# A change to a kernel

A Trainium2 kernel in raw Bass for eight cores. Each change is traced through the code before it is run; then its result is given, and at the end why.

## The inputs

From the reference program:

~~~python
kernel_name = 'mk_adaln_d1_jaxref_2048_075c8a'
~~~

The reference program's inputs, by name, type and shape, before any split over the cores:

~~~text
L0_attn_x: float32 [4, 2048, 2048]
L0_attn_wq: float32 [2048, 2048]
L0_attn_wk: float32 [2048, 2048]
L0_attn_wv: float32 [2048, 2048]
L0_attn_wo: float32 [2048, 2048]
L0_ffn_w1: float32 [8192, 2048]
L0_ffn_w2: float32 [8192, 2048]
L0_ffn_w3: float32 [2048, 8192]
L0_c: float32 [4, 2048]
L0_wmod: float32 [2048, 12288]
~~~

## The kernel

This version passes the check below. Parts that the changes do not touch are left out, as marked.

~~~python
import math
from contextlib import ExitStack
import numpy as np
import concourse.bass as bass
import concourse.mybir as mybir
from concourse.bass_utils import run_bass_kernel_spmd
F32 = mybir.dt.float32
BF16 = mybir.dt.bfloat16
AF = mybir.ActivationFunctionType
ALU = mybir.AluOpType
AX = mybir.AxisListType
B, T, D, NH, HD = 4, 2048, 2048, 16, 128
DFF = 8192
NKC = D // 128
NFC = DFF // 128
OWN = 1024
NTT = OWN // 128
SCALE_S = 1.0 / math.sqrt(HD)
MAGIC = 12582912.0
MODV = (2, 4, 3, 5)
TWO_PI = 2.0 * math.pi
CW1 = float(np.float32(TWO_PI))
CW2 = float(np.float32(np.float64(TWO_PI) - np.float64(np.float32(TWO_PI))))
CW3 = float(np.float64(TWO_PI) - np.float64(np.float32(TWO_PI)) - np.float64(CW2))
R2PI = float(np.float32(1.0 / TWO_PI))
PI_HALF = float(np.float32(math.pi / 2))
PI_HALF_LO = float(np.float64(math.pi / 2) - np.float64(np.float32(math.pi / 2)))
PI_F = float(np.float32(math.pi))
NU = NH * NTT
def unit_items(u):
    h, i = u // 8, u % 8
    if h < 12:
        g = h // 4 + 1
        p = [("K", h + 1, t) for t in range(4)] + [("Q", h + 1, t) for t in range(2)]
        p += [("V", g, 4 * (h % 4) + t) for t in range(4)]
        place = {0: (0, 1), 1: ("a", 2), 2: (3, "m0"), 3: ("a", 4),
                 4: (5, 6), 5: ("a", 7), 6: (8, "m1"), 7: ("a", 9)}[i]
    elif h < 15:
        p = [("K", h + 1, t) for t in range(4)] + [("Q", h + 1, t) for t in range(2)]
        place = {0: (0, None), 1: ("a", 1), 2: (2, "m0"), 3: ("a", None),
                 4: (3, None), 5: ("a", 4), 6: (5, "m1"), 7: ("a", None)}[i]
    else:
        p = []
        place = {0: (None, None), 1: ("a", None), 2: ("m0", None), 3: ("a", None),
                 4: (None, None), 5: ("a", None), 6: ("m1", None), 7: ("a", None)}[i]
    out = []
    for w in place:
        if w is None or (w == "a" and u < 3):
            out.append(None)
        elif w == "a":
            out.append(("AV", (u - 3) // 2, 0))
        elif w == "m0" or w == "m1":
            out.append(("M", 2 * h + (w == "m1"), 0))
        else:
            out.append(p[w])
    return out
ITEMS = []
for tg in range(4):
    ITEMS += [("V", 0, 4 * tg + t) for t in range(4)]
    ITEMS.append(("K", 0, tg))
    if tg < 2:
        ITEMS.append(("Q", 0, tg))
for u in range(NU):
    ITEMS += [it for it in unit_items(u) if it]
ITEMS.append(("AV", 63, 0))
INDEX = {it: n for n, it in enumerate(ITEMS)}
FREED = []
for n, it in enumerate(ITEMS):
    FREED.append(n // 2 + 1)
DONE = {it: n + 1 for it, n in INDEX.items()}
ROPE_ORDER = [n for n, it in enumerate(ITEMS) if it[0] in "KQ"]
ROPED = {ITEMS[n]: m for m, n in enumerate(ROPE_ORDER)}
PIECES = [("k", 0), ("q", 0)]
for h in range(NH):
    if h < 15:
        PIECES += [("k", h + 1), ("q", h + 1)]
    PIECES += [("m", 4 * h + j) for j in range(4)]
PIECE = {pc: n for n, pc in enumerate(PIECES)}
def piece_item(n):
    kind, i = PIECES[n]
    return {"k": ("K", i, 3), "q": ("Q", i, 1), "m": ("M", i // 2, 0)}[kind]
def piece_done(n):
    return DONE[piece_item(n)]
UNIT_OF = {it: u for u in range(NU) for it in unit_items(u) if it}
PIECES_AT = {u: [n for n in range(5, len(PIECES))
                 if UNIT_OF.get(piece_item(n - 5), -1) + 1 == u] for u in range(NU)}
NABS = 128
def build(nc):
    x_d = nc.dram_tensor("x", [T, D], F32, kind="ExternalInput").ap()
    cvec_d = nc.dram_tensor("cvec", [128, NKC], F32, kind="ExternalInput").ap()
    pos_d = nc.dram_tensor("pos", [1, T], F32, kind="ExternalInput").ap()
    wmc_d = nc.dram_tensor("wmc", [8, 128, NKC, 512], F32, kind="ExternalInput").ap()
    wmr_d = nc.dram_tensor("wmr", [D, 4 * D], F32, kind="ExternalInput").ap()
    wq_d = nc.dram_tensor("wq", [NH, 128, NKC, 128], F32, kind="ExternalInput").ap()
    wk_d = nc.dram_tensor("wk", [NH, 128, NKC, 128], F32, kind="ExternalInput").ap()
    wv_d = nc.dram_tensor("wv", [4, 128, NKC, 512], F32, kind="ExternalInput").ap()
    wo_d = nc.dram_tensor("wo", [4, 128, NKC, 512], F32, kind="ExternalInput").ap()
    w1_d = nc.dram_tensor("w1", [NFC, 128, NKC * 128], F32, kind="ExternalInput").ap()
    w2_d = nc.dram_tensor("w2", [NFC, 128, NKC * 128], F32, kind="ExternalInput").ap()
    w3_d = nc.dram_tensor("w3", [4 * 16, 128, 4 * 512], F32, kind="ExternalInput").ap()
    out_d = nc.dram_tensor("out", [OWN, D], F32, kind="ExternalOutput").ap()
    y_d = nc.dram_tensor("yspill", [NH, 128, OWN], BF16, kind="Internal").ap()
    x2_d = nc.dram_tensor("x2spill", [OWN, D], F32, kind="Internal").ap()
    row_d = nc.dram_tensor("modrow", [4, D], F32, kind="Internal").ap()
    eye_d = nc.inline_tensor(np.eye(128, dtype=np.float32), "eye").ap()
    r64 = np.arange(64, dtype=np.float32)
    fr = np.stack([r64, (r64 + 32) % 64, np.where(r64 < 32, 1.0, -1.0)], 1).astype(np.float32)
    fr_d = nc.inline_tensor(np.ascontiguousarray(fr), "frow").ap()
    base = (nc.sbuf_base + 31) & ~31
    def sb(name, shape, dtype, kb):
        return nc.alloc_sbuf_tensor_at(name, shape, dtype, offset=base + int(kb * 1024)).ap()
    idf = sb("idf", [128, 128], F32, 0)
    onf = sb("onf", [128, 128], F32, 0.5)
    idb = sb("idb", [128, 128], BF16, 1)
    smat = sb("smat", [128, NKC * 32], BF16, 1.25)
# ... lines 116 to 133 left out
    ksb = sb("ksb", [128, 2 * T], BF16, 69)
    qsb = sb("qsb", [128, 2 * OWN], BF16, 77)
    vsb = sb("vsb", [128, 2 * NKC * 512], BF16, 81)
    wvb = sb("wvb", [128, NKC * 512], BF16, 113)
    wrg = sb("wrg", [128, 5 * 2048], BF16, 129)
    pex = sb("pex", [128, 2 * 2048], BF16, 149)
    ptr = sb("ptr", [128, NKC * 512], BF16, 157)
    absr = sb("absr", [128, 4 * 1024], F32, 173)
    cosT = sb("cosT", [64, T], BF16, 189)
    sinT = sb("sinT", [64, T], BF16, 193)
# ... lines 144 to 155 left out
    rp = sb("rp", [64, 1024], F32, 93)
    ysb = sb("ysb", [128, NH * OWN], BF16, 5)
    wob = [sb("wo0", [128, NKC * 512], BF16, 113), sb("wo1", [128, NKC * 512], BF16, 81),
           sb("wo2", [128, NKC * 512], BF16, 37), sb("wo3", [128, NKC * 512], BF16, 53)]
    xres = sb("xres", [128, 2 * 2048], F32, 97)
# ... lines 161 to 165 left out
    sbb = sb("sbb", [128, 2048], F32, 173)
    hff = sb("hff", [128, NFC * OWN], BF16, 5)
    q12 = sb("q12", [128, NKC * OWN], BF16, 133)
    wld = sb("wld", [128, 4 * 1024], F32, 165)
    sqacc = sb("sqacc", [128, 1024], F32, 181)
# ... lines 171 to 183 left out
    PA = nc.alloc_psum_tensor("PA", [128, 2048], F32).ap()
    PB = nc.alloc_psum_tensor("PB", [128, 1024], F32).ap()
    PC = nc.alloc_psum_tensor("PC", [128, 1024], F32).ap()
    stack = ExitStack()
    def sem(name):
        return stack.enter_context(nc.semaphore(name))
    def sems(name, n):
        return [sem("%s%d" % (name, i)) for i in range(n)]
    ld_small, x_ld, mod_ld = sem("ld_small"), sems("x_ld", 4), sems("mod_ld", 4)
    wv_ld, wr_ld, abs_ld = sem("wv_ld"), sems("wr_ld", 5), sems("abs_ld", 4)
    wo_ld, row_st, y_st, y_ld = sems("wo_ld", 4), sem("row_st"), sems("y_st", 2), sem("y_ld")
    ga_ld, cs_ld, gb_ld = sem("ga_ld"), sem("cs_ld"), sem("gb_ld")
    xr_ld, x2_st = sems("xr_ld", 2), sems("x2_st", 2)
# ... lines 197 to 199 left out
    g_free = sems("g_free", 2)
    p_rot, p_kq, v_abs = sem("p_rot"), sem("p_kq"), sem("v_abs")
    v_max, v_bias, v_gate = sem("v_max"), sem("v_bias"), sem("v_gate")
    v_rec, v_norm, v_tc, v_row = sem("v_rec"), sem("v_norm"), sem("v_tc"), sem("v_row")
# ... lines 204 to 208 left out
    a_rope, a_silu, a_std, a_ln, a_exp = (
        sem("a_rope"), sem("a_silu"), sem("a_std"), sem("a_ln"), sem("a_exp"))
    a_abs, a_std2, a_h2, a_sq2 = sem("a_abs"), sem("a_std2"), sem("a_h2"), sem("a_sq2")
    a_rt, a_qm, a_q12, a_mg, a_su, a_sqh, a_bd = (
        sem("a_rt"), sem("a_qm"), sem("a_q12"), sem("a_mg"), sem("a_su"), sem("a_sqh"), sem("a_bd"))
    p_sb, p_sq, p_init = sem("p_sb"), sem("p_sq"), sem("p_init")
    pe_mod, pe_ln, pe_g, pe_s, pe_t = (
        sem("pe_mod"), sem("pe_ln"), sem("pe_g"), sem("pe_s"), sem("pe_t"))
    pe_ws, pe_wo, pe_qt, pe_du, pe_f, pe_bd = (
        sem("pe_ws"), sem("pe_wo"), sem("pe_qt"), sem("pe_du"), sem("pe_f"), sem("pe_bd"))
    pe_f2, pe_acc = sem("pe_f2"), sem("pe_acc")
    def part(t, i, n):
        return t[:, i * n:(i + 1) * n]
    G = [part(PC, 0, 512), part(PC, 1, 512)]
    TB = [part(PB, 0, 512).bitcast(BF16), part(PB, 1, 512).bitcast(BF16)]
    LNB = [part(PA, i, 512).bitcast(BF16) for i in range(4)] + TB
# ... lines 225 to 229 left out
    ACC = [part(PA, i, 512) for i in range(4)] + [part(PB, i, 512) for i in range(2)] + G
# ... lines 231 to 234 left out
    LAST_PROJ = DONE[("Q", 15, 1)]
    mxt, amx, ainv, s3, dd, ms, rs3, m3 = [part(tok8, i, 8) for i in range(8)]
    def freed_for(items):
        need = [0, 0]
        for it in items:
            n = INDEX[it]
            need[n % 2] = max(need[n % 2], FREED[n])
        return need
    def chunk(n):
        return flat[n // 128][(n % 128) * 131072:(n % 128 + 1) * 131072].rearrange(
            "(p n) -> p n", p=128)
    def ring_of(tau, hf):
        return 3 * tau + hf if tau < 128 else 384 + 2 * (tau - 128) + hf
    def sync_program(e):
        e.dma_start(out=cvec[:, 0:NKC], in_=cvec_d[:, :]).then_inc(ld_small, 16)
        e.dma_start(out=tab[:, 0:3], in_=fr_d[:, :]).then_inc(ld_small, 16)
        e.dma_start(out=idf[:, :], in_=eye_d[:, :]).then_inc(ld_small, 16)
        e.dma_start(out=rp[:, :],
                    in_=pos_d[0:1, 0:1024].broadcast_to((64, 1024))).then_inc(ld_small, 16)
        for t in range(4):
            e.dma_start(out=part(xrg, t, 2048),
                        in_=x_d[t * 128:(t + 1) * 128, :]).then_inc(x_ld[t], 16)
        e.wait_ge(v_rope, 12)
        e.dma_start(out=rp[:, :],
                    in_=pos_d[0:1, 1024:2048].broadcast_to((64, 1024))).then_inc(ld_small, 16)
        for t in range(4, 16):
            e.wait_ge(v_xh, t - 3)
            e.dma_start(out=part(xrg, t % 4, 2048),
                        in_=x_d[t * 128:(t + 1) * 128, :]).then_inc(x_ld[t % 4], 16)
        def load_abs(n):
            e.dma_start(out=part(absr, n % 4, 1024), in_=chunk(n)).then_inc(abs_ld[n % 4], 16)
        e.wait_ge(v_xh, 16)
        e.wait_ge(pe_ln, 32)
        for n in range(4):
            load_abs(n)
        for u in range(NU):
            for n in (2 * u + 4, 2 * u + 5):
                if n < 256:
                    e.wait_ge((a_abs, v_abs)[n % 2], (n - 4) // 2 + 1)
                    load_abs(n)
            p = (u - 4) // 2
            if u >= 4 and u % 2 == 0 and p < 60:
                n = INDEX[("AV", p, 0)]
                e.wait_ge(g_free[n % 2], FREED[n])
                e.dma_start(out=y_d[p // 4, :, (p % 4) * 256:(p % 4 + 1) * 256],
                            in_=part(yst, p % 2, 256)).then_inc(y_st[p % 2], 16)
            if u % 32 == 31:
                v = u // 32
                e.wait_ge(v_row, v + 1)
                for j in range(4):
                    e.dma_start(out=row_d[v:v + 1, j * 512:(j + 1) * 512],
                                in_=modacc[32 * j:32 * j + 1, :]).then_inc(row_st, 16)
            if u == 122:
                e.wait_ge(v_norm, 121)
                e.wait_ge(row_st, 64 * 3)
                e.dma_start(out=gab[:, :],
                            in_=row_d[0:1, :].broadcast_to((128, D))).then_inc(ga_ld, 16)
                e.wait_ge(pe_g, LAST_PROJ)
                e.wait_ge(y_st[0], 16 * 30)
                e.wait_ge(y_st[1], 16 * 30)
                e.dma_start(out=ysb[:, 0:15 * OWN].rearrange("p (h t) -> p h t", h=15),
                            in_=y_d[0:15, :, :].rearrange("h p t -> p h t")).then_inc(y_ld, 16)
        e.wait_ge(pe_g, DONE[("AV", 63, 0)])
        e.dma_start(out=part(xres, 0, 2048), in_=x_d[0:128, :]).then_inc(xr_ld[0], 16)
        e.wait_ge(a_abs, NABS)
        e.wait_ge(v_abs, NABS)
        e.dma_start(out=cbb[:, :], in_=row_d[1:2, :].broadcast_to((128, D))).then_inc(cs_ld, 16)
        e.dma_start(out=sbb[:, :], in_=row_d[2:3, :].broadcast_to((128, D))).then_inc(cs_ld, 16)
        e.dma_start(out=part(xres, 1, 2048), in_=x_d[128:256, :]).then_inc(xr_ld[1], 16)
        for tt in range(NTT):
            e.wait_ge(v_x2, 2 * tt + 2)
            e.dma_start(out=x2_d[tt * 128:(tt + 1) * 128, :],
                        in_=part(xres, tt % 2, 2048)).then_inc(x2_st[tt % 2], 16)
            if tt + 2 < NTT:
                e.wait_ge(x2_st[tt % 2], 16 * (tt // 2 + 1))
                e.wait_ge(a_h2, tt + 1)
                e.dma_start(out=part(xres, tt % 2, 2048),
                            in_=x_d[(tt + 2) * 128:(tt + 3) * 128, :]).then_inc(xr_ld[tt % 2], 16)
        def slot_free(n):
            m = n - 4
            if m < 0:
                e.wait_ge(v_cb, 8)
                e.wait_ge(p_sb, 8)
            elif m < 384 and m % 3 == 2:
                e.wait_ge(a_abs, NABS + m // 3 + 1)
            elif m < 384:
                e.wait_ge(v_t, 2 * (m // 3) + m % 3 + 1)
            else:
                e.wait_ge(v_t, 256 + m - 384 + 1)
        def load_tile(tau):
            src = (w1_d, w2_d)[tau % 2][tau // 2] if tau < 128 else w3_d[tau - 128]
            for hf in range(2):
                n = ring_of(tau, hf)
                slot_free(n)
                e.dma_start(out=part(wld, n % 4, 1024),
                            in_=part(src, hf, 1024)).then_inc(w_ld[n % 4], 16)
            if tau < 128:
                n = 3 * tau + 2
                slot_free(n)
                e.dma_start(out=part(wld, n % 4, 1024),
                            in_=chunk(256 + tau)).then_inc(w_ld[n % 4], 16)
# ... lines 336 to 340 left out
        def load_x2(m):
            dgq, tt = m // 8, m % 8
            e.dma_start(out=xo[tt][:, :],
                        in_=x2_d[tt * 128:(tt + 1) * 128, dgq * 512:(dgq + 1) * 512]).then_inc(
                x2_ld[tt], 16)
        def store_out(m):
            dgq, tt = m // 8, m % 8
            e.wait_ge(v_out, m + 1)
            e.dma_start(out=out_d[tt * 128:(tt + 1) * 128, dgq * 512:(dgq + 1) * 512],
                        in_=xo[tt][:, :]).then_inc(out_st[tt], 16)
        for j in range(64):
            load_tile(128 + j)
            if j == 4:
# ... lines 354 to 356 left out
                for m in range(8):
                    load_x2(m)
            if j % 16 == 4 and j > 16:
                for tt in range(8):
                    store_out(8 * (j // 16 - 1) + tt)
                for tt in range(8):
                    e.wait_ge(out_st[tt], 16 * (j // 16))
                    load_x2(8 * (j // 16) + tt)
        for tt in range(8):
            store_out(24 + tt)
        for tt in range(8):
            e.wait_ge(out_st[tt], 16 * 4)
    def gpsimd_program(e):
        for m in range(8):
            if m >= 4:
                e.wait_ge(pe_mod, m - 3)
            e.dma_start(out=part(mring, m % 4, NKC * 512),
                        in_=wmc_d[m].rearrange("p k n -> p (k n)")).then_inc(mod_ld[m % 4], 16)
        def load_piece(n):
            kind, i = PIECES[n]
            if n >= 5:
                e.wait_ge(pe_g, piece_done(n - 5))
            if kind == "m":
                v, kc = MODV[i // 16] - 2, i % 16
                src = wmr_d[kc * 128:(kc + 1) * 128, v * D:(v + 1) * D]
            else:
                src = (wk_d if kind == "k" else wq_d)[i].rearrange("p k n -> p (k n)")
            e.dma_start(out=part(wrg, n % 5, 2048), in_=src).then_inc(wr_ld[n % 5], 16)
        def load_wv(g):
            if g:
                e.wait_ge(pe_g, DONE[("V", g - 1, 15)])
            e.dma_start(out=wvb[:, :], in_=wv_d[g].rearrange("p k n -> p (k n)")).then_inc(wv_ld, 16)
        def load_wo(c):
            e.dma_start(out=wob[c][:, :],
                        in_=wo_d[c].rearrange("p k n -> p (k n)")).then_inc(wo_ld[c], 16)
        def rotate(kind, h, t):
            n = INDEX[(kind, h, t)]
            m = ROPED[(kind, h, t)]
            src = raw[m % 2]
            cs = slice(t * 512, (t + 1) * 512)
            dst = part(ksb, h % 2, T) if kind == "K" else part(qsb, h % 2, OWN)
            e.wait_ge(g_free[n % 2], FREED[n])
            if m:
                e.wait_ge(p_kq, m)
            e.tensor_tensor(out=rt2[0:32, :], in0=src[32:64, :], in1=sinT[32:64, cs],
                            op=ALU.mult).then_inc(p_rot)
            e.tensor_tensor(out=rt2[32:64, :], in0=src[0:32, :], in1=sinT[0:32, cs],
                            op=ALU.mult).then_inc(p_rot)
            e.wait_ge(p_rot, 3 * m + 2)
            e.tensor_tensor(out=src[0:64, :], in0=src[0:64, :], in1=cosT[:, cs],
                            op=ALU.mult).then_inc(p_rot)
            e.tensor_copy(out=dst[64:128, cs], in_=src[64:128, :])
            e.wait_ge(p_rot, 3 * m + 3)
            e.tensor_tensor(out=dst[0:64, cs], in0=src[0:64, :], in1=rt2[:, :],
                            op=ALU.add).then_inc(p_kq)
        load_wv(0)
        for n in range(5):
            load_piece(n)
        for tg in range(4):
            rotate("K", 0, tg)
            if tg < 2:
                rotate("Q", 0, tg)
        for u in range(NU):
            h = u // 8
            if u % 32 == 0 and h < 12:
                load_wv(h // 4 + 1)
            for n in PIECES_AT[u]:
                load_piece(n)
            if u == 104:
                e.wait_ge(pe_g, DONE[("AV", 47, 0)])
                load_wo(0)
                load_wo(1)
            for it in unit_items(u):
                if it and it[0] in "KQ":
                    rotate(*it)
        e.wait_ge(pe_g, LAST_PROJ)
        load_wo(2)
        load_wo(3)
        e.wait_ge(cs_ld, 32)
        for tt in range(NTT):
            e.wait_ge(v_cb, tt + 1)
            e.tensor_tensor(out=h2b[tt % 2][:, :], in0=h2b[tt % 2][:, :], in1=sbb[:, :],
                            op=ALU.add).then_inc(p_sb)
        e.wait_ge(v_q, NTT)
        e.memset(sqacc[:, :], 0.0).then_inc(p_init)
        e.wait_ge(p_init, 1)
        for f in range(NFC):
            e.wait_ge(a_sqh, f + 1)
            if f:
                e.wait_ge(p_sq, f)
            e.tensor_tensor(out=sqacc[:, :], in0=sqacc[:, :], in1=ubuf[:, :],
                            op=ALU.add).then_inc(p_sq)
    def vector_program(e):
        e.memset(cst[:, 0:1], 1e-5)
        e.memset(cst[:, 1:2], 1e-6)
        e.memset(cst[:, 2:3], MAGIC)
        e.memset(tab[:, 3:4], 10000.0)
        e.memset(onf[:, :], 1.0).then_inc(v_const)
        hl2 = hl.rearrange("p (k t) -> p k t", t=2)
        e.wait_ge(a_silu, 1)
        e.tensor_copy(out=hl2[:, :, 0], in_=cvec[:, NKC:2 * NKC]).then_inc(v_hl)
        e.wait_ge(v_hl, 1)
        e.tensor_tensor(out=hl2[:, :, 1], in0=cvec[:, NKC:2 * NKC], in1=hl2[:, :, 0],
                        op=ALU.subtract).then_inc(v_hl)
        e.tensor_copy(out=smat.rearrange("p (k t) -> p k t", t=32),
                      in_=hl2[:, :, 0:1].broadcast_to((128, NKC, 32))).then_inc(v_hl)
# ... lines 463 to 465 left out
        for q in range(4):
# ... lines 467 to 488 left out
            if tb == 0:
                e.tensor_scalar_add(out=rr[:, :], in0=rr[:, :], scalar1=PI_HALF).then_inc(v_rope)
                e.wait_ge(v_rope, n + 7)
                e.tensor_scalar_add(out=rr[:, :], in0=rr[:, :], scalar1=PI_HALF_LO).then_inc(v_rope)
            else:
                e.tensor_scalar(out=ra[:, :], in0=rr[:, :], scalar1=-PI_F, scalar2=CW1,
                                op0=ALU.is_lt, op1=ALU.mult).then_inc(v_rope)
# ... lines 496 to 505 left out
        def ln_evict(m):
            tg, kp = m // 8, m % 8
            e.wait_ge(pe_ln, m + 1)
            for kc in (2 * kp, 2 * kp + 1):
                e.tensor_scalar(out=h_sb[:, kc * T + tg * 512:kc * T + (tg + 1) * 512],
                                in0=part(LNB[m % 6], kc % 2, 512), scalar1=modc[:, kc:kc + 1],
                                scalar2=modc[:, 16 + kc:17 + kc], op0=ALU.mult,
                                op1=ALU.add).then_inc(v_ln)
# ... lines 514 to 551 left out
        def add_row(i):
            n, v = INDEX[("M", i, 0)], i // 8
            e.wait_ge(pe_g, n + 1)
            if i % 8 == 0:
                if v:
# ... lines 557 to 563 left out
            if i % 8 == 7:
                e.wait_ge(g_free[n % 2], FREED[n])
                if v == 0 or v == 3:
                    ng = 4 if v else 0
                    e.tensor_scalar(out=modt[:, :], in0=modacc[:, :], scalar1=0.0, scalar2=2.0,
                                    op0=ALU.is_ge, op1=ALU.mult).then_inc(v_gate)
# ... lines 570 to 576 left out
                                        scalar1=0.25).then_inc(v_gate)
                    e.wait_ge(v_gate, ng + 4)
                    e.tensor_tensor(out=modacc[:, :], in0=modacc[:, :], in1=modt[:, :],
                                    op=ALU.mult).then_inc(v_row)
                else:
                    e.tensor_scalar_add(out=modacc[:, :], in0=modacc[:, :],
                                        scalar1=1.0 if v == 1 else 0.0).then_inc(v_row)
        def unit_evict(it):
            if it and it[0] == "M":
                add_row(it[1])
        def copy_t(u):
            for hf in range(2):
                e.wait_ge(pe_t, 2 * u + hf + 1)
                e.tensor_copy(out=ptr4[:, 8 * hf:8 * hf + 8, u % 4 * 128:(u % 4 + 1) * 128],
                              in_=TB[hf].rearrange("p (k s) -> p k s", k=8)).then_inc(v_tc)
        def abs_sum(n):
            e.wait_ge(abs_ld[n % 4], 16 * (n // 4 + 1))
            e.tensor_reduce(out=accw[:, n:n + 1], in_=part(absr, n % 4, 1024), axis=AX.X,
                            op=ALU.add, apply_absolute_value=True).then_inc(v_abs)
        for u in range(NU):
            e.wait_ge(pe_s, u + 1)
            e.tensor_reduce(out=nm[:, u % 4:u % 4 + 1], in_=PA[:, :], axis=AX.X, op=ALU.max,
                            negate=True).then_inc(v_max)
            e.wait_ge(v_max, u + 1)
            e.tensor_scalar_mul(out=nm[:, 4 + u % 4:5 + u % 4], in0=nm[:, u % 4:u % 4 + 1],
                                scalar1=SCALE_S).then_inc(v_bias)
            if u:
                unit_evict(unit_items(u - 1)[1])
            abs_sum(2 * u + 1)
            e.wait_ge(a_exp, u + 1)
            e.reciprocal(out=lsum[:, 4 + u % 4:5 + u % 4],
                         in_=lsum[:, u % 4:u % 4 + 1]).then_inc(v_rec)
            e.wait_ge(v_rec, u + 1)
            e.tensor_scalar_mul(out=part(pex, u % 2, 2048), in0=part(pex, u % 2, 2048),
                                scalar1=lsum[:, 4 + u % 4:5 + u % 4]).then_inc(v_norm)
            if u:
                copy_t(u - 1)
            unit_evict(unit_items(u)[0])
        copy_t(NU - 1)
        e.wait_ge(a_abs, NABS)
        e.wait_ge(v_abs, NABS)
        e.tensor_reduce(out=wss[:, 0:2], in_=accw[:, 0:256].rearrange("p (w n) -> p w n", w=2),
                        axis=AX.X, op=ALU.add).then_inc(v_ws)
        def residual(tt):
            xt = part(xres, tt % 2, 2048)
            e.wait_ge(xr_ld[tt % 2], 16 * (tt // 2 + 1))
            for c in range(2):
                e.wait_ge(pe_wo, 4 * tt + 2 * c + 2)
                if tt or c:
                    e.wait_ge(v_x2, 2 * tt + c)
                e.tensor_tensor(out=atmp[:, :], in0=part(PA, c, 1024), in1=part(gab, c, 1024),
                                op=ALU.mult).then_inc(v_ev)
                e.wait_ge(v_ev, 2 * tt + c + 1)
                e.tensor_tensor(out=part(xt, c, 1024), in0=part(xt, c, 1024), in1=atmp[:, :],
                                op=ALU.add).then_inc(v_x2)
            e.wait_ge(v_x2, 2 * tt + 2)
            if tt:
                e.wait_ge(v_ag2, tt)
            for c in range(4):
                i = e.bn_stats(out=st[:, c * 6:(c + 1) * 6], in_=part(xt, c, 512))
            i.then_inc(v_bn2)
            e.wait_ge(v_bn2, tt + 1)
            e.bn_aggr(out=mv[:, 0:2], in_=st[:, :]).then_inc(v_ag2)
        def token_scale(tt):
            n = 6 * tt
            e.wait_ge(p_sb, tt + 1)
            e.tensor_reduce(out=tk[:, 1:2], in_=h2b[tt % 2][:, :], axis=AX.X, op=ALU.max,
                            apply_absolute_value=True).then_inc(v_mx2)
            if tt == 0:
# ... lines 646 to 665 left out
        def quantise(tt):
            e.wait_ge(a_qm, tt + 1)
            e.tensor_scalar_add(out=qtb[tt % 2][:, :], in0=h2b[tt % 2][:, :],
                                scalar1=-MAGIC).then_inc(v_q)
            e.wait_ge(v_tk, 6 * tt + 4)
            if tt:
                e.wait_ge(pe_du, tt)
            e.tensor_scalar_mul(out=dg1[:, :], in0=idf[:, :],
                                scalar1=d1c[:, tt:tt + 1]).then_inc(v_dg)
        def put_du(tt):
            e.wait_ge(pe_du, tt + 1)
            e.tensor_copy(out=part(du1, tt, 128), in_=G[1][:, 0:128]).then_inc(v_du)
# ... lines 678 to 702 left out
        def make_tern(tau):
            if 3 <= tau < 131:
                e.wait_ge(pe_f, 2 * (tau - 3) + 2)
            elif tau >= 131 and tau % 16 == 2:
                e.wait_ge(pe_acc, 8 * ((tau - 131) // 16 + 1))
            elif tau >= 131:
                e.wait_ge(pe_f2, 15 * ((tau - 131) // 16) + (tau - 131) % 16 + 1)
            tn = part(tern, tau % 3, 2048)
# ... lines 711 to 717 left out
        def gate_mult(f):
            e.wait_ge(pe_f, 4 * f + 4)
            e.wait_ge(a_su, f + 1)
            e.tensor_tensor(out=part(hff, f, OWN), in0=ubuf[:, :], in1=U2[f % 2],
                            op=ALU.mult).then_inc(v_h)
            e.wait_ge(v_h, f + 1)
            if f:
                e.wait_ge(v_mx, 2 * f)
                e.tensor_tensor(out=mxb[:, :], in0=mxb[:, :], in1=part(hff, f, OWN),
                                op=ALU.max).then_inc(v_mx)
            else:
                e.tensor_copy(out=mxb[:, :], in_=part(hff, 0, OWN)).then_inc(v_mx)
            e.wait_ge(v_mx, 2 * f + 1)
            e.scalar_tensor_tensor(out=mxb[:, :], in0=part(hff, f, OWN), scalar=-1.0,
                                   in1=mxb[:, :], op0=ALU.mult, op1=ALU.max).then_inc(v_mx)
        make_tern(0)
        make_tern(1)
        e.wait_ge(v_du, NTT)
        for f in range(NFC):
            if f:
                gate_mult(f - 1)
            if f == NFC - 1:
                e.wait_ge(a_abs, NABS + 128)
                e.tensor_reduce(out=wss[:, 2:3], in_=accw[:, 256:384], axis=AX.X,
                                op=ALU.add).then_inc(v_ws)
# ... lines 743 to 774 left out
        def quant3(k3):
            e.tensor_tensor(out=part(qt3, k3 % 2, 1024), in0=part(hff, k3, OWN), in1=sbc[:, :],
                            op=ALU.mult).then_inc(v_qt)
            e.wait_ge(v_qt, k3 + 1)
            e.tensor_scalar(out=part(hff, k3, OWN), in0=part(qt3, k3 % 2, 1024), scalar1=MAGIC,
                            scalar2=MAGIC, op0=ALU.add, op1=ALU.subtract).then_inc(v_q3)
        def out_scale():
            e.tensor_tensor(out=dd, in0=d2c[:, :], in1=d2c[:, :], op=ALU.mult).then_inc(v_bd)
            e.wait_ge(pe_bd, 3)
            e.wait_ge(v_bd, 8)
            e.scalar_tensor_tensor(out=ms, in0=PB[:, 0:8], scalar=1.0 / DFF, in1=dd, op0=ALU.mult,
                                   op1=ALU.mult).then_inc(v_bd)
        def out_scale2():
            e.wait_ge(a_bd, 1)
            e.reciprocal(out=rs3, in_=ms).then_inc(v_bd)
            e.wait_ge(v_bd, 10)
            e.tensor_tensor(out=m3, in0=mxt, in1=rs3, op=ALU.mult).then_inc(v_bd)
            e.wait_ge(v_bd, 11)
            e.tensor_scalar(out=m3, in0=m3, scalar1=1e-5, scalar2=1.0 / 127.0, op0=ALU.max,
                            op1=ALU.mult).then_inc(v_bd)
            e.wait_ge(v_bd, 12)
            e.tensor_scalar_mul(out=m3, in0=m3, scalar1=wsm[:, 2:3]).then_inc(v_bd)
            e.wait_ge(v_bd, 13)
            e.wait_ge(gb_ld, 16)
        def finish(m):
            dgq, tt = m // 8, m % 8
            e.wait_ge(pe_acc, m + 1)
            e.scalar_tensor_tensor(out=part(etmp, m % 2, 512), in0=ACC[tt], scalar=m3[:, tt:tt + 1],
                                   in1=part(gbb, dgq, 512), op0=ALU.mult,
                                   op1=ALU.mult).then_inc(v_acc)
            e.wait_ge(x2_ld[tt], 16 * (dgq + 1))
            e.wait_ge(v_acc, m + 1)
            e.tensor_tensor(out=xo[tt][:, :], in0=xo[tt][:, :], in1=part(etmp, m % 2, 512),
                            op=ALU.add).then_inc(v_out)
# ... lines 809 to 821 left out
    def scalar_program(e):
# ... lines 823 to 840 left out
        def ln_std(t):
            e.wait_ge(v_ag, t + 1)
            e.activation(out=mv[:, 2:3], in_=mv[:, 1:2], func=AF.Sqrt,
                         bias=cst[:, 0:1]).then_inc(a_std)
        def ln_evict(m):
            tg, kp = m // 8, m % 8
            e.wait_ge(pe_ln, m + 1)
            for kc in (2 * kp, 2 * kp + 1):
                e.activation(out=h_sb[:, kc * T + tg * 512:kc * T + (tg + 1) * 512],
                             in_=part(LNB[m % 6], kc % 2, 512), func=AF.Identity,
                             scale=modc[:, kc:kc + 1], bias=modc[:, 16 + kc:17 + kc]).then_inc(a_ln)
        def evict(it):
            if it is None or it[0] == "M":
                return
            n = INDEX[it]
            ps = G[n % 2]
            e.wait_ge(pe_g, n + 1)
            if it[0] in "KQ":
                m = ROPED[it]
                if m >= 2:
                    e.wait_ge(p_kq, m - 1)
                e.activation(out=raw[m % 2][:, :], in_=ps[:, :],
                             func=AF.Identity).then_inc(g_free[n % 2])
            elif it[0] == "V":
                _, g, t = it
                e.activation(out=part(part(vsb, g % 2, NKC * 512), t, 512), in_=ps[:, :],
                             func=AF.Identity).then_inc(g_free[n % 2])
            else:
                p = it[1]
                if p < 60:
                    if p >= 2:
                        e.wait_ge(y_st[p % 2], 16 * (p // 2))
                    dst = part(yst, p % 2, 256)
                else:
                    dst = part(part(ysb, 15, OWN), p - 60, 256)
                e.activation(out=dst, in_=ps[:, 0:256], func=AF.Identity).then_inc(g_free[n % 2])
        for t in range(4):
            ln_std(t)
        e.wait_ge(v_ca, 2)
        for kp in range(0, 8, 2):
            ln_evict(kp)
        for tg in range(4):
            for t in range(4):
                evict(("V", 0, 4 * tg + t))
                if tg < 3:
                    ln_std(4 * tg + 4 + t)
            if tg < 3:
                for kp in range(0, 8, 2):
                    ln_evict(8 * tg + 8 + kp)
            evict(("K", 0, tg))
            if tg < 2:
                evict(("Q", 0, tg))
        def abs_sum(n, buf, ld, cnt):
            e.wait_ge(ld, cnt)
            e.activation(out=buf, in_=buf, func=AF.Abs, accum_out=accw[:, n:n + 1]).then_inc(a_abs)
        for u in range(NU):
            if u:
                evict(unit_items(u - 1)[1])
            e.wait_ge(v_bias, u + 1)
            if u >= 2:
                e.wait_ge(pe_t, 2 * u - 2)
            e.activation(out=part(pex, u % 2, 2048), in_=PA[:, :], func=AF.Exp,
                         bias=nm[:, 4 + u % 4:5 + u % 4], scale=SCALE_S,
                         accum_out=lsum[:, u % 4:u % 4 + 1]).then_inc(a_exp)
            evict(unit_items(u)[0])
            n = 2 * u
            abs_sum(n, part(absr, n % 4, 1024), abs_ld[n % 4], 16 * (n // 4 + 1))
        evict(("AV", 63, 0))
        def norm2(tt):
            e.wait_ge(v_rs2, 2 * tt + 2)
            if tt >= 2:
                e.wait_ge(v_q, tt - 1)
            e.activation(out=h2b[tt % 2][:, :], in_=part(xres, tt % 2, 2048), func=AF.Identity,
                         scale=mv[:, 3:4], bias=tk[:, 0:1]).then_inc(a_h2)
        def square2(tt):
            e.wait_ge(p_sb, tt + 1)
            if tt >= 2:
                e.wait_ge(pe_qt, 2 * tt - 2)
            e.activation(out=qtb[tt % 2][:, :], in_=h2b[tt % 2][:, :], func=AF.Square,
                         accum_out=tk[:, 7:8]).then_inc(a_sq2)
            e.wait_ge(a_sq2, tt + 1)
            e.activation(out=tk[:, 2:3], in_=tk[:, 7:8], func=AF.Sqrt, scale=1.0 / D,
                         bias=cst[:, 1:2]).then_inc(a_rt)
        def scale2(tt):
            e.wait_ge(v_tk, 6 * tt + 6)
            e.activation(out=h2b[tt % 2][:, :], in_=h2b[tt % 2][:, :], func=AF.Identity,
                         scale=tk[:, 6:7], bias=cst[:, 2:3]).then_inc(a_qm)
        def copy_q(tt):
            for hf in range(2):
                e.wait_ge(pe_qt, 2 * tt + hf + 1)
                e.activation(out=q123[:, 8 * hf:8 * hf + 8, tt * 128:(tt + 1) * 128],
                             in_=TB[hf].rearrange("p (k s) -> p k s", k=8),
                             func=AF.Identity).then_inc(a_q12)
        for tt in range(NTT + 1):
            if tt:
# ... lines 936 to 947 left out
        def round_w(tau):
            col = tau % 2 if tau < 128 else 2
            if tau == 0:
                e.wait_ge(v_ws, 3)
            elif tau == 128:
                e.wait_ge(v_ws, 6)
            for hf in range(2):
# ... lines 955 to 959 left out
            if tau < 128:
                n = 3 * tau + 2
                abs_sum(256 + tau, part(wld, n % 4, 1024), w_ld[n % 4], 16 * (n // 4 + 1))
        def square_h(f):
            e.wait_ge(v_h, f + 1)
            e.activation(out=ubuf[:, :], in_=part(hff, f, OWN), func=AF.Square).then_inc(a_sqh)
        round_w(0)
        round_w(1)
# ... lines 968 to 981 left out
    def tensor_program(e):
# ... lines 983 to 1007 left out
        def bank_wait(n):
            if n >= 2:
                e.wait_ge(g_free[n % 2], FREED[n - 2])
        def project(kind, h, t):
            n = INDEX[(kind, h, t)]
            bank_wait(n)
            if kind == "V":
                if t == 0:
                    e.wait_ge(wv_ld, 16 * (h + 1))
                for kc in range(NKC):
                    i = e.matmul(G[n % 2], h_sb[:, kc * T + t * 128:kc * T + (t + 1) * 128],
                                 part(wvb, kc, 512), start=(kc == 0), stop=(kc == NKC - 1))
            else:
                pc = PIECE[(kind.lower(), h)]
                if t == 0:
                    e.wait_ge(wr_ld[pc % 5], 16 * (pc // 5 + 1))
                for kc in range(NKC):
                    i = e.matmul(G[n % 2], part(part(wrg, pc % 5, 2048), kc, 128),
                                 h_sb[:, kc * T + t * 512:kc * T + (t + 1) * 512],
                                 start=(kc == 0), stop=(kc == NKC - 1))
            i.then_inc(pe_g)
        def weigh_values(p):
            n, h = INDEX[("AV", p, 0)], p // 4
# ... lines 1031 to 1036 left out
            for kk in range(NKC):
                i = e.matmul(G[n % 2][:, 0:256],
                             vs[:, kk * 512 + (h % 4) * 128:kk * 512 + (h % 4 + 1) * 128],
                             ptr[:, kk * 512 + (p % 2) * 256:kk * 512 + (p % 2 + 1) * 256],
                             start=(kk == 0), stop=(kk == NKC - 1))
            i.then_inc(pe_g)
        def mod_rows(i):
            n = INDEX[("M", i, 0)]
            bank_wait(n)
            for r in range(2):
                pc = PIECE[("m", 2 * i + r)]
                kc = (2 * i + r) % 16
                e.wait_ge(wr_ld[pc % 5], 16 * (pc // 5 + 1))
                for j in range(4):
                    ins = e.matmul(G[n % 2][32 * j:32 * j + 32, :], part(smat, kc, 32),
                                   part(part(wrg, pc % 5, 2048), j, 512),
                                   start=(r == 0), stop=(r == 1))
            ins.then_inc(pe_g)
        def item(it):
            if it is None:
                return
            if it[0] == "AV":
                weigh_values(it[1])
            elif it[0] == "M":
                mod_rows(it[1])
            else:
                project(*it)
        def scores(u):
            h, i = u // 8, u % 8
            if i == 0:
                e.wait_ge(p_kq, 6 * (h + 1))
            if u:
                e.wait_ge(a_exp, u)
            for kb in range(4):
                ins = e.matmul(part(PA, kb, 512), part(part(qsb, h % 2, OWN), i, 128),
                               part(part(ksb, h % 2, T), kb, 512), start=True, stop=True)
            ins.then_inc(pe_s)
        def transpose_p(u):
            e.wait_ge(v_norm, u + 1)
            for hf in range(2):
                if u:
                    e.wait_ge(v_tc, 2 * u - 1 + hf)
                for j in range(8):
                    i = e.matmul(part(TB[hf], j, 128), part(part(pex, u % 2, 2048), 8 * hf + j, 128),
                                 idb[:, :], is_transpose=True)
                i.then_inc(pe_t)
        ln_transpose(0)
        for tg in range(4):
            e.wait_ge(a_ln, 8 * tg + 8)
            e.wait_ge(v_ln, 8 * tg + 8)
            for t in range(4):
                project("V", 0, 4 * tg + t)
            if tg < 3:
                ln_transpose(tg + 1)
            project("K", 0, tg)
            if tg < 2:
                project("Q", 0, tg)
        for u in range(NU):
            scores(u)
            item(unit_items(u)[0])
            if u:
                transpose_p(u - 1)
            item(unit_items(u)[1])
        transpose_p(NU - 1)
        weigh_values(63)
        def transpose_q(tt):
            e.wait_ge(v_q, tt + 1)
            for hf in range(2):
                if tt:
                    e.wait_ge(a_q12, 2 * tt - 1 + hf)
                for j in range(8):
                    i = e.matmul(part(TB[hf], j, 128), part(qtb[tt % 2], 8 * hf + j, 128),
                                 idb[:, :], is_transpose=True)
                i.then_inc(pe_qt)
            e.wait_ge(v_dg, tt + 1)
            if tt:
                e.wait_ge(v_du, tt)
            e.matmul(G[1][:, 0:128], onf[:, :], dg1[:, :], start=True, stop=True).then_inc(pe_du)
        e.wait_ge(y_ld, 16)
        for b, cnt in enumerate(freed_for([("AV", p, 0) for p in range(60, 64)])):
            e.wait_ge(g_free[b], cnt)
        e.wait_ge(a_exp, NU)
        for tt in range(NTT):
            for c in range(4):
                if tt == 0:
                    e.wait_ge(wo_ld[c], 16)
                else:
                    e.wait_ge(v_ev, 2 * tt - 1 + c // 2)
                for kc in range(NKC):
                    i = e.matmul(part(PA, c, 512),
                                 ysb[:, kc * OWN + tt * 128:kc * OWN + (tt + 1) * 128],
                                 part(wob[c], kc, 512), start=(kc == 0), stop=(kc == NKC - 1))
                i.then_inc(pe_wo)
                if tt == 0 and c == 1:
                    e.wait_ge(v_ws, 1)
                    e.matmul(G[0][:, 0:2], onf[:, :], wss[:, 0:2], start=True,
                             stop=True).then_inc(pe_ws)
                if tt >= 2 and c == 1:
                    transpose_q(tt - 2)
        transpose_q(NTT - 2)
        transpose_q(NTT - 1)
        e.wait_ge(a_q12, 16)
        e.wait_ge(v_ev, 16)
        e.wait_ge(v_du, NTT)
        for f in range(NFC):
            for w, us in enumerate((U1, U2)):
                e.wait_ge(v_tern, 2 * f + w + 1)
                if f >= 2:
                    e.wait_ge((v_u1, v_h)[w], f - 1)
                tn = part(tern, (2 * f + w) % 3, 2048)
                for th in range(2):
                    for kc in range(NKC):
                        i = e.matmul(part(us[f % 2], th, 512), part(tn, kc, 128),
                                     q12[:, kc * OWN + th * 512:kc * OWN + (th + 1) * 512],
                                     start=(kc == 0), stop=(kc == NKC - 1))
                    i.then_inc(pe_f)
                if f == NFC - 1 and w == 0:
                    e.wait_ge(v_h, NFC - 1)
                    e.wait_ge(v_ws, 4)
# ... lines 1156 to 1172 left out
        for j in range(64):
# ... lines 1174 to 1178 left out
            for tt in range(8):
                if g == 0 and dgq:
                    e.wait_ge(v_acc, 8 * (dgq - 1) + tt + 1)
                for k in range(4):
                    k3 = 4 * g + k
                    i = e.matmul(ACC[tt], hff[:, k3 * OWN + tt * 128:k3 * OWN + (tt + 1) * 128],
                                 part(tn, k, 512), start=(k3 == 0), stop=(k3 == NFC - 1))
                if g == 15:
# ... lines 1187 to 1196 left out
def _host_prep(inputs, b, half):
    x = np.asarray(inputs["L0_attn_x"][b])
    own = half * OWN
    pos = (np.arange(T) + own) % T
    c = np.asarray(inputs["L0_c"][b])
    return {"x": np.ascontiguousarray(x[pos]).astype(np.float32),
            "cvec": np.ascontiguousarray(c.reshape(NKC, 128).T).astype(np.float32),
            "pos": pos.astype(np.float32).reshape(1, T)}
def _til(w, no, ni):
    return np.ascontiguousarray(
        np.asarray(w).reshape(no // 128, 128, ni // 128, 128).transpose(0, 3, 2, 1)
    ).astype(np.float32)
def _wide(w):
    return np.ascontiguousarray(
        np.asarray(w).T.reshape(NKC, 128, 4, 512).transpose(2, 1, 0, 3)).astype(np.float32)
# ... lines 1212 to 1229 left out
def kernel(**inputs):
# ... lines 1231 to 1241 left out
    for core in range(8):
        b, half = core // 2, core % 2
        own = half * OWN
        out[b, own:own + OWN, :] = res.results[core]["out"]
    return out
~~~

## The check

Each version is built for the chip and then run in the instruction-level simulator with its race detector on. The run must end, and the outputs must be finite and agree with the reference within bounds. A version can fail by a data race, a semaphore race, a deadlock, NaN or inf, wrong values, a read of memory that it has not written, or a refusal by the build. The simulator fills memory that was never written with NaN and refuses most reads of bytes that still belong to an earlier tile. The race detector takes semaphore waits and drains, with what follows from them, as order. Queue order serves between TensorE's matmuls and transposes, except in the row-tile case below; on another engine it does not order a compute instruction's write after an earlier compute instruction's read, whatever the distance. It also counts as data races, when nothing orders them, two engines on one PSUM bank and 32-partition quadrant, reads included; two matmuls from different row tiles of one tiling mode into one bank and quadrant; and two Pool instructions in which different Q7 cores both read or both write the same 16 partitions, the cores being counted from each operand's start partition. A wait on an engine's compute instruction covers its earlier compute instructions. Most reads of SBUF or PSUM bytes last written under another tensor's name are refused, padding included.

## Change 1, to the kernel above

~~~diff
--- before.py
+++ after.py
@@ -33,16 +33,16 @@
         g = h // 4 + 1
         p = [("K", h + 1, t) for t in range(4)] + [("Q", h + 1, t) for t in range(2)]
         p += [("V", g, 4 * (h % 4) + t) for t in range(4)]
-        place = {0: (0, 1), 1: ("a", 2), 2: (3, "m0"), 3: ("a", 4),
-                 4: (5, 6), 5: ("a", 7), 6: (8, "m1"), 7: ("a", 9)}[i]
+        place = {0: (0, 1), 1: (2, "a"), 2: (3, "m0"), 3: (4, "a"),
+                 4: (5, 6), 5: (7, "a"), 6: (8, "m1"), 7: (9, "a")}[i]
     elif h < 15:
         p = [("K", h + 1, t) for t in range(4)] + [("Q", h + 1, t) for t in range(2)]
-        place = {0: (0, None), 1: ("a", 1), 2: (2, "m0"), 3: ("a", None),
-                 4: (3, None), 5: ("a", 4), 6: (5, "m1"), 7: ("a", None)}[i]
+        place = {0: (0, None), 1: (1, "a"), 2: (2, "m0"), 3: (None, "a"),
+                 4: (3, None), 5: (4, "a"), 6: (5, "m1"), 7: (None, "a")}[i]
     else:
         p = []
-        place = {0: (None, None), 1: ("a", None), 2: ("m0", None), 3: ("a", None),
-                 4: (None, None), 5: ("a", None), 6: ("m1", None), 7: ("a", None)}[i]
+        place = {0: (None, None), 1: (None, "a"), 2: ("m0", None), 3: (None, "a"),
+                 4: (None, None), 5: (None, "a"), 6: ("m1", None), 7: (None, "a")}[i]
     out = []
     for w in place:
         if w is None or (w == "a" and u < 3):
@@ -84,7 +84,11 @@
 UNIT_OF = {it: u for u in range(NU) for it in unit_items(u) if it}
 PIECES_AT = {u: [n for n in range(5, len(PIECES))
                  if UNIT_OF.get(piece_item(n - 5), -1) + 1 == u] for u in range(NU)}
-NABS = 128
+ABS_AT = [range(9 * u // 4, min(256, 9 * (u + 1) // 4)) for u in range(NU)]
+ON_DVE = [n % 9 in (1, 4, 7) for n in range(256)]
+ABS_CNT = [sum(1 for m in range(n + 1) if ON_DVE[m] == ON_DVE[n]) for n in range(256)]
+NABS_D = sum(ON_DVE)
+NABS = 256 - NABS_D
 def build(nc):
     x_d = nc.dram_tensor("x", [T, D], F32, kind="ExternalInput").ap()
     cvec_d = nc.dram_tensor("cvec", [128, NKC], F32, kind="ExternalInput").ap()
@@ -268,10 +272,10 @@
         for n in range(4):
             load_abs(n)
         for u in range(NU):
-            for n in (2 * u + 4, 2 * u + 5):
-                if n < 256:
-                    e.wait_ge((a_abs, v_abs)[n % 2], (n - 4) // 2 + 1)
-                    load_abs(n)
+            for n in ABS_AT[u]:
+                if n + 4 < 256:
+                    e.wait_ge(v_abs if ON_DVE[n] else a_abs, ABS_CNT[n])
+                    load_abs(n + 4)
             p = (u - 4) // 2
             if u >= 4 and u % 2 == 0 and p < 60:
                 n = INDEX[("AV", p, 0)]
@@ -289,15 +293,17 @@
                 e.wait_ge(row_st, 64 * 3)
                 e.dma_start(out=gab[:, :],
                             in_=row_d[0:1, :].broadcast_to((128, D))).then_inc(ga_ld, 16)
+            if u in (118, 120, 124):
+                h0, h1 = {118: (0, 7), 120: (7, 14), 124: (14, 15)}[u]
                 e.wait_ge(pe_g, LAST_PROJ)
-                e.wait_ge(y_st[0], 16 * 30)
-                e.wait_ge(y_st[1], 16 * 30)
-                e.dma_start(out=ysb[:, 0:15 * OWN].rearrange("p (h t) -> p h t", h=15),
-                            in_=y_d[0:15, :, :].rearrange("h p t -> p h t")).then_inc(y_ld, 16)
+                e.wait_ge(y_st[0], 32 * h1)
+                e.wait_ge(y_st[1], 32 * h1)
+                e.dma_start(out=ysb[:, h0 * OWN:h1 * OWN].rearrange("p (h t) -> p h t", h=h1 - h0),
+                            in_=y_d[h0:h1, :, :].rearrange("h p t -> p h t")).then_inc(y_ld, 16)
         e.wait_ge(pe_g, DONE[("AV", 63, 0)])
         e.dma_start(out=part(xres, 0, 2048), in_=x_d[0:128, :]).then_inc(xr_ld[0], 16)
         e.wait_ge(a_abs, NABS)
-        e.wait_ge(v_abs, NABS)
+        e.wait_ge(v_abs, NABS_D)
         e.dma_start(out=cbb[:, :], in_=row_d[1:2, :].broadcast_to((128, D))).then_inc(cs_ld, 16)
         e.dma_start(out=sbb[:, :], in_=row_d[2:3, :].broadcast_to((128, D))).then_inc(cs_ld, 16)
         e.dma_start(out=part(xres, 1, 2048), in_=x_d[128:256, :]).then_inc(xr_ld[1], 16)
@@ -386,9 +392,10 @@
             if g:
                 e.wait_ge(pe_g, DONE[("V", g - 1, 15)])
             e.dma_start(out=wvb[:, :], in_=wv_d[g].rearrange("p k n -> p (k n)")).then_inc(wv_ld, 16)
-        def load_wo(c):
-            e.dma_start(out=wob[c][:, :],
-                        in_=wo_d[c].rearrange("p k n -> p (k n)")).then_inc(wo_ld[c], 16)
+        def load_wo(c, q):
+            e.dma_start(out=part(wob[c], q, 2048),
+                        in_=wo_d[c][:, 4 * q:4 * q + 4, :].rearrange("p k n -> p (k n)")).then_inc(
+                wo_ld[c], 16)
         def rotate(kind, h, t):
             n = INDEX[(kind, h, t)]
             m = ROPED[(kind, h, t)]
@@ -422,16 +429,15 @@
                 load_wv(h // 4 + 1)
             for n in PIECES_AT[u]:
                 load_piece(n)
-            if u == 104:
+            if 98 <= u < 114 and u % 2 == 0:
                 e.wait_ge(pe_g, DONE[("AV", 47, 0)])
-                load_wo(0)
-                load_wo(1)
+                load_wo((u - 98) // 8, (u - 98) // 2 % 4)
+            elif 118 <= u < 126:
+                e.wait_ge(pe_g, LAST_PROJ)
+                load_wo(2 + (u - 118) // 4, (u - 118) % 4)
             for it in unit_items(u):
                 if it and it[0] in "KQ":
                     rotate(*it)
-        e.wait_ge(pe_g, LAST_PROJ)
-        load_wo(2)
-        load_wo(3)
         e.wait_ge(cs_ld, 32)
         for tt in range(NTT):
             e.wait_ge(v_cb, tt + 1)
@@ -602,7 +608,9 @@
                                 scalar1=SCALE_S).then_inc(v_bias)
             if u:
                 unit_evict(unit_items(u - 1)[1])
-            abs_sum(2 * u + 1)
+            for n in ABS_AT[u]:
+                if ON_DVE[n]:
+                    abs_sum(n)
             e.wait_ge(a_exp, u + 1)
             e.reciprocal(out=lsum[:, 4 + u % 4:5 + u % 4],
                          in_=lsum[:, u % 4:u % 4 + 1]).then_inc(v_rec)
@@ -614,7 +622,7 @@
             unit_evict(unit_items(u)[0])
         copy_t(NU - 1)
         e.wait_ge(a_abs, NABS)
-        e.wait_ge(v_abs, NABS)
+        e.wait_ge(v_abs, NABS_D)
         e.tensor_reduce(out=wss[:, 0:2], in_=accw[:, 0:256].rearrange("p (w n) -> p w n", w=2),
                         axis=AX.X, op=ALU.add).then_inc(v_ws)
         def residual(tt):
@@ -903,8 +911,10 @@
                          bias=nm[:, 4 + u % 4:5 + u % 4], scale=SCALE_S,
                          accum_out=lsum[:, u % 4:u % 4 + 1]).then_inc(a_exp)
             evict(unit_items(u)[0])
-            n = 2 * u
-            abs_sum(n, part(absr, n % 4, 1024), abs_ld[n % 4], 16 * (n // 4 + 1))
+            for n in ABS_AT[u]:
+                if not ON_DVE[n]:
+                    abs_sum(n, part(absr, n % 4, 1024), abs_ld[n % 4], 16 * (n // 4 + 1))
+        evict(unit_items(NU - 1)[1])
         evict(("AV", 63, 0))
         def norm2(tt):
             e.wait_ge(v_rs2, 2 * tt + 2)
@@ -1112,14 +1122,14 @@
             if tt:
                 e.wait_ge(v_du, tt)
             e.matmul(G[1][:, 0:128], onf[:, :], dg1[:, :], start=True, stop=True).then_inc(pe_du)
-        e.wait_ge(y_ld, 16)
+        e.wait_ge(y_ld, 48)
         for b, cnt in enumerate(freed_for([("AV", p, 0) for p in range(60, 64)])):
             e.wait_ge(g_free[b], cnt)
         e.wait_ge(a_exp, NU)
         for tt in range(NTT):
             for c in range(4):
                 if tt == 0:
-                    e.wait_ge(wo_ld[c], 16)
+                    e.wait_ge(wo_ld[c], 64)
                 else:
                     e.wait_ge(v_ev, 2 * tt - 1 + c // 2)
                 for kc in range(NKC):
~~~

### Trace

1. The diff, hunk by hunk.
- `place`: in odd units the AV item moves from slot 0 to slot 1; this touches `ITEMS`, `INDEX`, `FREED`, `DONE`, `UNIT_OF`, `PIECES_AT`.
- New `ABS_AT`, `ON_DVE`, `ABS_CNT`, `NABS_D`, `NABS`.
- Sync: `load_abs(n + 4)` after the wait for chunk n; ring `absr`, `abs_ld`.
- Sync: the `ysb` load split into three at u = 118, 120, 124; `y_ld` now 3 × 16; `v_abs` wait becomes `NABS_D`.
- Pool: `load_wo` in quarters, moved to u = 98..112 and 118..125; `wo_ld` now 64.
- Vector and Scalar: abs work by `ABS_AT`; one extra Scalar `evict` at the tail.
- Tensor: waits `y_ld` 48 and `wo_ld[c]` 64.

2. Item lists. For h < 12: i=0 K0,K1; i=1 K2,AV; i=2 K3,M; i=3 Q0,AV; i=4 Q1,V0; i=5 V1,AV; i=6 V2,M; i=7 V3,AV. Each p index 0..9 appears once. For 12 ≤ h < 15: K0; K1,AV; K2,M; AV; K3; Q0,AV; Q1,M; AV. All six appear. AV p sits at u = 2p+3: p=0 at u=3, p=47 at u=97, p=62 at u=127, then `("AV", 63, 0)` appended. K3 and Q1 keep their units, so `PIECES_AT` keeps its units.

3. Does every item still get evicted, in bank order? Scalar evicts `unit_items(u)[0]` in unit u and slot 1 at the start of unit u+1. Unit 127 slot 1 is AV62, which no loop trip evicts; the new `evict(unit_items(NU - 1)[1])` does, before AV63. Vector takes M items the same way, and unit 127 has none. `bank_wait` makes item n wait for `FREED[n - 2]`, so `g_free` increments from Scalar and Vector on one bank are chained through the matmul, leaving no ambiguous count.

4. `ptr` ring: AV p reads copies of units 2p and 2p+1. Tensor runs it in unit 2p+3, now after `transpose_p(2p+2)`, whose copy goes to slot (2p+2)%4, outside the 256 columns read. Slot (2p)%4 is rewritten by `copy_t(2p+4)`, after `pe_t` from unit 2p+5, later in Tensor order than AV p. The Trainium skill states that matmuls start and complete in program order, so `pe_t` covers that read. At the tail, `transpose_p(127)` uses slot 3, last read by AV61. The opening waits of `weigh_values` are left out.

5. `vsb` halves: the last AV of group g is p = 16g+15 at u = 32g+33. The first V of g+2 arrives at u = 32g+36, and its eviction waits on its own later `pe_g`. No overlap.

6. Could the later AV deadlock? Scalar at the start of unit 2p+4 waits for AV p. That needs `v_norm` 2p+3 from Vector unit 2p+2, and the copies of unit 2p+1, made in Vector unit 2p+2. Neither needs Scalar unit 2p+4. M in slot 1 of i=2 needs the item two before, in heads 1 to 14 the AV of i=1; Scalar frees it at the start of its i=2 unit, before `a_exp` of that unit. Its Vector eviction in unit 3 frees AV of unit 3, and `scores(3)` precedes both. The chain moves.

7. `yst`: sync in unit 2p+4 waits `g_free` for AV p, evicted at the start of Scalar unit 2p+4. That eviction waits `y_st` 16·(p//2), the store of p-2, issued in sync unit 2p. p=2: Scalar unit 8 needs the store of sync unit 4. p=59: unit 122 needs the store of p=57, issued at 118 ahead of the new block there. No cycle.

8. Abs ring by hand: `ABS_AT[0]` = 0,1; [1] = 2,3; [2] = 4,5; [3] = 6,7,8; [113] = 254,255; from 114 empty, since range(256,256) and range(258,256) hold nothing. All 256 are covered once. DVE count: 28·3 from 252, plus residue 1 from residues 0..3, gives 85; `NABS` = 171. `ABS_CNT[0]` = 1 on Scalar, `ABS_CNT[1]` = 1 on Vector, `ABS_CNT[4]` = 2 on Vector.

9. A slot now passes between engines: does any read or in-place Abs race the reload? Load n+4 waits for the sum of n on the engine that does it, with an exact count. Each `abs_ld[n % 4]` has one DMA in flight. A unit has at most three chunks, so n-4 always lies in an earlier unit and its reload is issued in an earlier sync unit. Last reload is 255, from n=251. The `accw` columns stay disjoint; the final reduce waits 171 and 85.

10. Later uses of `NABS` are on `a_abs`: `NABS + m // 3 + 1` and `NABS + 128`, right with 171. Every printed `v_abs` total is `NABS_D`. Parts of `sync_program`, `make_tern` and `round_w` are left out.

11. `ysb` loads: head h1 needs pairs p < 4·h1, half per parity: 16·2·h1 = 32·h1. u=118 waits 224, u=120 waits 448, u=124 waits 480. By u=118 stores through p=57 are issued, and by 122 through 59, so all are reachable. Can an intermediate count be met by the wrong DMA? Store p is issued only after its eviction waited for store p-2, so each `y_st` has one in flight and counts are exact. The slices [0:7), [7:14), [14:15) cover 15 heads; total 48 on `y_ld`.

12. Removed block at u=122: the `ysb` load loses the preceding `v_norm` 121 and `row_st` waits. What needed them? `gab` still stands behind both. The `ysb` range is 5..37 KiB; `h_sb` holds 16·2048·2 = 64 KiB, its declaration left out, and the projections that read it end at `LAST_PROJ`, Q15,1 in u=118 slot 0. The wait on it stays. Scalar's AV60..63 writes go to head 15, outside the loads.

13. Does `pe_g >= LAST_PROJ` at Pool u=118 block itself, since rotate(Q,15,1) follows? Q15,1 is rope m=95. Its bank predecessor n-2 is Q15,0, m=94, whose eviction waits `p_kq` 93, and rotations through 94 are issued by Pool u=117. Piece 87 is loaded at u=107. Only the projection, not its rotation, is awaited. It proceeds, and sync at 118 likewise needs nothing from itself.

14. `wo` quarters: u = 98..104 give c=0, q=0..3; 106..112 give c=1; 118..121 c=2; 122..125 c=3. Each writes 2048 columns from `[:, 4q:4q+4, :]`, 4·512 = 2048. The fp32 to bf16 cast is issued from Pool, where the Trainium skill places DMA casts. `wo1` (81..97) covers `vsb` half 0, last read by AV47 at u=97; `wo0` covers `wvb`, last read by V(3,15) at u=95. Both lie behind `DONE[("AV", 47, 0)]`. `wo2`/`wo3` (37..69) are gated by `LAST_PROJ`. The Tensor wait of 64 is the full total of four DMAs.

15. Weighing: no printed line yields a fault. The riskiest new access is the `absr` slot shared between Scalar's in-place Abs and Vector's reduce, closed by `e.wait_ge(v_abs if ON_DVE[n] else a_abs, ABS_CNT[n])`. The early `ysb` load is second, closed by the kept `LAST_PROJ` and `32 * h1` waits. The forecast is a pass.

Verdict before the run: it passes the check (chance of passing: 87 in 100).

### Result

The version passed the check. It also gave the right result on a Trainium2 chip.

## Why change 1 passed

A near version deadlocked:

~~~text
DeadlockException: Deadlock detected!
simulate(): machine quiescent with 5 timeline(s) still parked — deadlock:
  Core 0: PE is stuck at I-19383 (EventSemaphore, just after kernel.py:1047): g_free0 (Sem163) is 127 and must be >= 128. Everything found on this core that adds to it has run; DVE I-5498 (TensorTensor, kernel.py:568) is the last in program order.
  Core 0: DVE is stuck at I-5581 (EventSemaphore, just before kernel.py:635): pe_wo (Sem222) is 0 and must be >= 2. PE I-19402 (Matmult, kernel.py:1135) would add 1, but comes 19 instructions after I-19383, where PE is stuck; 31 more instructions would add to it.
[cut]
~~~

From that version to this one:

~~~diff
--- before.py
+++ after.py
@@ -915,4 +915,5 @@
                 if not ON_DVE[n]:
                     abs_sum(n, part(absr, n % 4, 1024), abs_ld[n % 4], 16 * (n // 4 + 1))
+        evict(unit_items(NU - 1)[1])
         evict(("AV", 63, 0))
         def norm2(tt):
~~~

The place most easily broken is the tail. Change 1 moves each AV item to slot 1 of its odd unit, and slot 1 of a unit is evicted by Scalar only at the start of the next unit. Unit 127 has no next unit; its slot 1 holds AV 62, since (127 - 3) // 2 = 62. The line `evict(unit_items(NU - 1)[1])` copies it. In the kernel before the change AV 62 stood in slot 0 and slot 1 was `None`, so `evict(unit_items(u)[0])` covered it.

The near version lacks only that line. There are 256 items; AV 62 is index 254, bank 0, and `FREED` gives 254 // 2 + 1 = 128. Before the output projection Tensor waits `e.wait_ge(g_free[b], cnt)` with that 128. The message shows `g_free0` at 127, needing 128, with every increment already run. Vector then starves in `residual(0)`, whose first `pe_wo` wait is for 2, reported at 0. AV 63 is bank 1 and cannot supply the count. The same missing copy would leave columns 512 to 767 of head 15 in `ysb` unwritten; the deadlock comes first.

The deciding rule comes from the code: every item needs exactly one eviction, which raises its bank's `g_free`. The message confirms it.

The trace in hindsight. Step 3 decided it: it found that no loop trip evicts AV 62 and named the added line that does. The recount agrees: 85 and 171 chunks, AV 62 in unit 127, waits of 224, 448 and 480, piece 87 loaded at unit 107, rope 95 for the last Q. Step 4 left the opening waits of `weigh_values` unseen, step 10 parts of three routines, and steps 12 and 14 rest on an unprinted offset for `h_sb`. The simulator's pass settles those doubts for the checker, and the chip gave the right result in its run. Step 15 ranked the `absr` ring as riskiest, while the near version broke at the tail that step 3 had closed.

To carry over. When work moves to a slot that a software-pipelined loop drains one trip later, check that the last trip's slot is drained after the loop, and compare the final semaphore total with the wait that follows.
